# A change to a kernel

A Trainium2 kernel in raw Bass. Each change is traced through the code before it is run; then its result is given, and at the end why.

## The inputs

From the reference program:

~~~python
kernel_name = 'mk_adaln_d1_jaxref_r4_5ee368'
~~~

The reference program's inputs, by name, type and shape:

~~~text
L0_attn_x: float32 [4, 512, 512]
L0_attn_wq: float32 [512, 3072]
L0_attn_wkv_a: float32 [512, 192]
L0_attn_wkv_b: float32 [128, 4096]
L0_attn_wo: float32 [2048, 512]
L0_ffn_wa: float32 [512, 16]
L0_ffn_rg: float32 [16, 512, 256]
L0_ffn_rgb: float32 [16, 256]
L0_ffn_rw1: float32 [16, 512, 256]
L0_ffn_rb1: float32 [16, 256]
L0_ffn_rw2: float32 [16, 256, 512]
L0_ffn_rb2: float32 [16, 512]
L0_ffn_sg: float32 [2, 512, 256]
L0_ffn_sgb: float32 [2, 256]
L0_ffn_sw1: float32 [2, 512, 256]
L0_ffn_sb1: float32 [2, 256]
L0_ffn_sw2: float32 [2, 256, 512]
L0_ffn_sb2: float32 [2, 512]
L0_c: float32 [4, 512]
L0_wmod: float32 [512, 3072]
~~~

## The kernel

This version passes the check below. Parts that the changes do not touch are left out, as marked.

~~~python
from contextlib import ExitStack
import numpy as np
import concourse.bass as bass
from concourse import mybir
ALU = mybir.AluOpType
ACT = mybir.ActivationFunctionType
AX = mybir.AxisListType
F32 = mybir.dt.float32
F32R = mybir.dt.float32r
BF16 = mybir.dt.bfloat16
I32 = mybir.dt.int32
U32 = mybir.dt.uint32
B, S, D = 4, 512, 512
H, NOPE, ROPE, VD, LORA = 16, 128, 64, 128, 128
E, SH, F = 16, 2, 256
P = 128
DC = D // P
FC = F // P
TB = S // P
# ... lines 20 to 25 left out
TOP = 2
PB = P
NBLK = (B * S * TOP - E) // PB + E
# ... lines 29 to 33 left out
    def __init__(self, eng, sem, base=0):
        self.eng, self.sem, self.base, self.n = eng, sem, base, 0
# ... lines 36 to 41 left out
class Kernel:
    def __init__(self, nc, ctx, ins, out):
# ... lines 44 to 54 left out
        self.mhl_d = d("mhl_d", [H // 2, P, 2, 2, D], F32)
        self.w1s_d = d("w1s_d", [NE, P, DC, 2, 2 * F], F32)
        self.w2s_d = d("w2s_d", [NE, P, FC, 2, D], F32)
# ... lines 58 to 64 stand in the diff
    def ps(self, name, shape, dt, ctx):
        return ctx.enter_context(self.nc.psum_tensor(name, shape, dt))
    def sem(self, name):
        self.sems.append(self.nc.alloc_semaphore(name=name))
        return self.sems[-1]
# ... lines 70 to 81 left out
class Front:
    def __init__(self, K, ctx):
        sb = lambda n, s, d: K.sb(n, s, d, ctx)
# ... lines 85 to 94 left out
    def stats(self, nc, dve, b, x, seen):
# ... lines 96 to 101 left out
        dve.sem_inc(self.step_v, 1)
# ... lines 103 to 106 left out
        nc.vector.tensor_scalar(self.ve[:, :], self.mv[:, :, 1], EPS, None, ALU.add).then_inc(self.var_ok, 1)
    def norm(self, nc, dve, b, x):
        dve.wait_ge(self.rstd_ok, b + 1)
        for t in range(TB):
            m = nc.vector.tensor_scalar(x[:, t], x[:, t], self.mv[:, t, 0:1], self.rs[:, t:t + 1], ALU.subtract, ALU.mult)
# ... lines 112 to 115 left out
class Batch:
# ... lines 117 to 129 left out
        self.K = K
    def load_w(self, sp, g, u):
        sp.dma_start(self.wqk[:, u].rearrange("p s c n -> p (s c n)").bitcast(F32),
                     self.K.wqk_d[bass.ds(g % H, 1)].rearrange("a p s c n -> p (a s c n)")).then_inc(self.w_in[u], 16)
    def load_q(self, sp, g, u):
        sp.dma_start(self.qpe[:, u].bitcast(F32), self.K.qpe_d.rearrange("b g (h r) k n -> (b g h) (r k) n", r=HALF)[bass.ds(g, 1)]
                     .rearrange("a p n -> p (a n)")).then_inc(self.q_in[u], 16)
    def raw(self, sp, b, e, q, shared):
        g_, w_, d_ = ("sg", "sw1", "sw2") if shared else ("rg", "rw1", "rw2")
        one = bass.ds(e, 1)
# ... lines 140 to 154 left out
        sb = lambda n, s, d: K.sb(n, s, d, ctx)
# ... lines 156 to 167 left out
def stage_front(K, N, X, A, W, modcol):
# ... lines 169 to 181 left out
    with ExitStack() as ctx:
        sb = lambda n, s, d: K.sb(n, s, d, ctx)
# ... lines 184 to 191 left out
        hf = N.acc[:, 0:2]
        cf = N.acc[:, 2]
        kr = N.acc[:, 3]
        qc = N.t[:, :, :].rearrange("p (a b) n -> p a b n", a=2)
        qr = N.h[:, :, :].rearrange("p (a b) n -> p a b n", a=2)
        tab = N.rows
        cs, csg = N.t[0:B, 0], N.t[0:B, 1]
        maskf = N.acc[:, 3, 0:P]
# ... lines 200 to 225 left out
        def sync(sp):
# ... lines 227 to 287 left out
            sp.dma_start(N.rows[:, :, :], K.ins["c_rope"].rearrange("a p n -> p a n")).then_inc(t_in, 16)
# ... lines 289 to 332 left out
        def gpsimd(pool):
            def add(b, g):
                pool.wait_ge(q_rd, b * NG + g + 3)
                nc.gpsimd.tensor_tensor(qr[:, g % 2, 0], qc[:, 0, 0], qc[:, 1, 1], ALU.subtract)
                nc.gpsimd.tensor_tensor(qr[:, g % 2, 1], qc[:, 0, 1], qc[:, 1, 0], ALU.add).then_inc(rot, 1)
# ... lines 338 to 355 left out
        def scalar(act):
# ... lines 357 to 392 left out
            for u in range(2):
                act.sem_inc(out_h[u], 16)
                act.sem_inc(out_q[u], 16)
            act.sem_inc(out_k, KST)
            act.sem_inc(out_c, 16)
# ... lines 398 to 442 left out
        def vector(dve):
# ... lines 444 to 451 left out
            def h_whole_low(b, c):
                v = b % 2
                dve.wait_ge(h_hi, b * DC + c + 1)
                nc.vector.tensor_scalar(hf[:, c % 2], px[:, c % 2], mc[:, v, 1, c:c + 1], mc[:, v, 0, c:c + 1],
                                        ALU.mult, ALU.add).then_inc(h_full, 1)
# ... lines 457 to 464 left out
            def mod_row(v):
# ... lines 466 to 469 left out
                if v == 4:
                    nc.vector.tensor_scalar(m, pr, 1.0, None, ALU.add).then_inc(mod_ev, 1)
# ... lines 472 to 482 left out
                dve.sem_inc(mod_ok, 1)
# ... lines 484 to 486 left out
            def rope_key(b):
# ... lines 488 to 491 left out
                nc.vector.tensor_tensor(qc[0:ROPE, 1, 0], pc[ROPE:P, 1], tab[ROPE:P, 3], ALU.mult).then_inc(k_rd, 1)
                dve.wait_ge(k_rd, b + 2)
                nc.vector.tensor_tensor(kr, qc[:, 0, 0], qc[:, 1, 0], ALU.add).then_inc(k_rot, 1)
# ... lines 495 to 508 left out
            dve.sem_inc(q_rd, 2)
            for credit in (r_lo, k_rd, rot):
                dve.sem_inc(credit, 1)
            dve.wait_ge(silu, 1)
            nc.vector.tensor_tensor(csg, csg, cs, ALU.mult).then_inc(silu, 1)
# ... lines 514 to 528 left out
            nc.vector.tensor_scalar(W.mrow[:, 1], pm[0:B], 1.0, None, ALU.add).then_inc(row_ok, 1)
# ... lines 530 to 677 left out
class SecondNorm:
    def __init__(self, K, ctx):
        self.K = K
        sb = lambda n, s, d: K.sb(n, s, d, ctx)
        self.acc = sb("n_acc", [P, TB, D], F32)
        self.x = sb("n_x", [P, TB, D], F32)
        self.t = sb("n_t", [P, TB, D], F32)
        self.h_w = sb("n_h", [P, TB, RW], F32)
        self.rows_w = sb("n_rows", [P, 4, RW], F32)
        self.h, self.rows = self.h_w[:, :, 0:D], self.rows_w[:, :, 0:D]
# ... lines 688 to 697 left out
        self.h2_out, self.base_out, self.xs_zero = s("n_h2_out"), s("n_base_out"), s("n_xs_zero")
        self.named = s("n_named")
    def prepare(self, pool):
# ... lines 701 to 710 left out
        nc.gpsimd.memset(self.acc[:, :, :], 0.0).then_inc(self.acc_used, 1)
# ... lines 712 to 717 left out
        K = self.K
# ... lines 719 to 721 left out
    def steps(self, pool, b, n, base, freed=None, ready=None):
        K, nc, tt = self.K, self.K.nc, self.K.nc.gpsimd.tensor_tensor
# ... lines 724 to 726 left out
        def tiles(out, a, b_, op, sem):
            for i in range(0, TB, size):
                ins = tt(out[:, i:i + size], a[:, i:i + size], b_(i), op)
                if sem is ch.sem:
                    ins.then_inc(sem, 1)
                    ch.n += 1
            if sem is ch.sem:
# ... lines 734 to 738 left out
        tiles(t, self.acc, row(0), ALU.mult, ch.sem)
        if freed is None:
            nc.gpsimd.memset(self.acc[:, :, :], 0.0).then_inc(self.acc_used, 1)
        else:
            pool.sem_inc(freed, 1)
# ... lines 744 to 746 left out
        for i in range(TB):
            nc.gpsimd.tensor_scalar(self.h[:, i], self.x[:, i], self.mv[:, i, 0:1], self.rs[:, i:i + 1],
                                    ALU.subtract, ALU.mult).then_inc(ch.sem, 1)
            ch.n += 1
        pool.wait_ge(ch.sem, ch.base + ch.n)
        tiles(h, h, row(2), ALU.mult, ch.sem)
        tiles(h, h, row(1), ALU.add, ch.sem)
        if ready is None:
            pool.dma_start(K.h2_d[b * S:(b + 1) * S].rearrange("(t p) n -> p t n", p=P), h[:, :, :]).then_inc(self.h2_out, 16)
        else:
            pool.sem_inc(ready, 1)
        tiles(t, h, lambda i: self.b2[:, :].unsqueeze(1).broadcast_to([P, size, D]), ALU.add, ch.sem)
        tiles(x, x, row(3), ALU.mult, ch.sem)
        tiles(base, x, tile_of(t), ALU.add, ch.sem)
# ... lines 761 to 764 left out
    def stats(self, dve, n, fresh=True):
# ... lines 766 to 770 left out
        dve.sem_inc(self.step, 1)
# ... lines 772 to 774 left out
        nc.vector.tensor_scalar(self.ve[:, :], self.mv[:, :, 1], EPS, None, ALU.add).then_inc(self.var_ok, 1)
def stage_attention(K, N, X, A, front, rotated, mask_z):
# ... lines 777 to 784 left out
    with ExitStack() as ctx:
        sb = lambda n, s, d: K.sb(n, s, d, ctx)
# ... lines 787 to 797 left out
        acc = N.acc
# ... lines 799 to 861 left out
        with nc.Block() as block:
            @block.sync
            def _(sp):
# ... lines 865 to 867 left out
                def load_m(n, v):
                    sp.dma_start(mh[:, v].rearrange("p u s n -> p (u s n)").bitcast(F32),
                                 K.mhl_d[bass.ds(n % PAIRS, 1)].rearrange("a p u s n -> (a p) (u s n)")).then_inc(mh_in[v], 16)
                def keep(b, e, q):
                    one, o = bass.ds(e, 1), q % 2 * (D // 2)
# ... lines 873 to 926 left out
            def _(pool):
# ... lines 928 to 946 left out
                pool.sem_inc(landed_h, 1)
                pool.wait_ge(b_in[1], 32)
                pool.sem_inc(landed, 1)
                for r in range(0, NBLK, TB):
# ... lines 951 to 960 stand in the diff
                    if b + 1 < B:
                        pool.wait_ge(qp, H * b)
# ... lines 963 to 965 left out
                    pool.sem_inc(landed_c, 1)
                    if b + 1 < B:
                        pool.wait_ge(h_in[(b + 1) % 2], 16 * (b // 2 + 1))
                        pool.sem_inc(landed_h, 1)
                        pool.wait_ge(b_in[(b + 1) % 2], 32 * (b // 2 + 1))
                        pool.sem_inc(landed, 1)
# ... lines 972 to 980 left out
            def _(act):
# ... lines 982 to 993 left out
                def o_high(g, n, s, fresh):
                    act.wait_ge(pv, g + 1)
                    if not fresh:
                        act.wait_ge(ot, n * 4 - 3)
                    nc.scalar.activation(oT[:, s, 0], psY[:, :], ACT.Copy).then_inc(o_hi, 1)
                def p_high(g):
                    for k, (src, dst, _) in enumerate(groups):
                        act.wait_ge(pt, g * 3 + k + 1)
                        nc.scalar.activation(pT[:, 0, dst], src, ACT.Copy).then_inc(p_hi, 1)
# ... lines 1003 to 1025 left out
                for b in range(2):
                    act.sem_inc(ws_out[b], 32)
# ... lines 1028 to 1032 left out
            def _(dve):
                front_vector(dve)
                for landed_ in (landed_h, landed, landed_c):
                    dve.sem_inc(landed_, 1)
                for credit in (o_lo, p_lo):
                    dve.sem_inc(credit, 1)
                dve.sem_inc(ac, TB)
# ... lines 1040 to 1042 left out
                def softmax(g, between):
                    for i in range(TB):
                        dve.wait_ge(sc, g * 4 + max(i + 1, 2))
                        dve.sem_inc(step_d, 1)
                        w = (i + 1) * P
                        nc.vector.tensor_tensor_reduce(out=pr[i], in0=score[i][:, 0:w], in1=mask[:, S - w:S], scale=-1.0,
                                                       scalar=3e38, op0=ALU.add, op1=ALU.min,
# ... lines 1050 to 1053 left out
                def q_low(g):
                    dve.wait_ge(q_hi, g + 1)
                    nc.vector.scalar_tensor_tensor(out=qT[:, 1], in0=psX[:, :], scalar=SCALE, in1=qT[:, 0].bitcast(F32),
                                                   op0=ALU.mult, op1=ALU.subtract).then_inc(q_lo, 1)
# ... lines 1058 to 1060 left out
                def p_low(g):
                    for k, (src, dst, _) in enumerate(groups):
                        dve.wait_ge(p_hi, g * 3 + k + 1)
                        nc.vector.tensor_tensor(pT[:, 1, dst], src, pT[:, 0, dst].bitcast(F32), ALU.subtract).then_inc(p_lo, 1)
# ... lines 1065 to 1067 left out
                def add_out(n, t, src=psZ[:, :]):
# ... lines 1069 to 1072 left out
                    nc.vector.tensor_tensor(acc[:, t], src, acc[:, t], ALU.add).then_inc(ac, 1)
                def pair(n, v, early, last, phase, norm):
                    for u in range(2):
# ... lines 1076 to 1091 left out
                        if norm is not None:
# ... lines 1093 to 1101 left out
            def _(pe):
                def qproj(g, u, transposed):
# ... lines 1104 to 1106 left out
                    h_ = lambda c, s: hT[:, bass.ds((g // H) % 2, 1), c, s].rearrange("p a n -> p (a n)")
                    split3(nc, psX[:, :], [(wqk[:, u, 0, c], wqk[:, u, 1, c], h_(c, 0), h_(c, 1))
                                           for c in range(DC)]).then_inc(qp, 1)
                def scores(g, u):
# ... lines 1111 to 1113 left out
                    for i in range(TB):
# ... lines 1115 to 1117 left out
                        k_ = lambda src, s: src[:, bass.ds((g // H) % 2, 1), s, 0:w].rearrange("p a n -> p (a n)")
# ... lines 1119 to 1136 left out
                def transposes(g):
                    pe.wait_ge(nr, g * 4 + 4)
                    for k, (dst, _, parts) in enumerate(groups):
                        for j, o in parts:
                            for i in range(j, TB):
                                m = nc.tensor.transpose(dst[:, o + (i - j) * P:o + (i - j + 1) * P],
                                                        pr[i][:, j * P:(j + 1) * P], K.ident[:, :])
                        m.then_inc(pt, 1)
                def output(n, v, t, dst=psZ[:, :], ahead=0):
# ... lines 1146 to 1149 left out
                    split3(nc, dst, [(oT[:, v * 2 + u, 0, q], oT[:, v * 2 + u, 1, q], mh[:, v, u, 0], mh[:, v, u, 1])
# ... lines 1151 to 1170 left out
                pe.sem_inc(ot, 1)
# ... lines 1172 to 1177 left out
def stage_ffn(K, N):
    nc = K.nc
    NU = SH * FC
    LAST = B - 1
    RS = 3
    XS = 4
    NS = E + E * E + NBLK + P
    JL = NBLK // XS
    with ExitStack() as ctx:
        sb = lambda n, s, d, c=ctx: K.sb(n, s, d, c)
# ... lines 1188 to 1193 left out
        got = ring1[:, 0:RS].rearrange("p r c s n -> p (r c s) n").bitcast(F32)
        ys = sb("s_y", [P, 2, D], F32)
        with ExitStack() as own:
            lt = sb("s_lt", [2 * E, S], F32, own)
        oh = sb("s_oh", [P, XS, P], F32R)
        with ExitStack() as own:
            hx = sb("s_hx", [P, 2, TB, RW], F32, own)
        with ExitStack() as own:
            xT = sb("s_xT", [P, 2, 2, DC, PB], F32R, own)
            eT = sb("s_eT", [P, 2, 2, FC, PB], F32R, own)
            bs = sb("s_bs", [P, 2, 2 * F], F32R, own)
        at = sb("s_at", [P, 2 * TB, D], F32)
        sb("s_tail", [P, 2 * TB * EXT], F32)
        bst = lt[0:2 * SH, 0:F]
        bT = sb("s_bT", [P, FC, 2 * SH], F32)
        waf = sb("s_waf", [P, DC, E], F32)
# ... lines 1210 to 1216 stand in the diff
        sel = sb("s_sel", [P, NBLK], F32)
        row = sb("s_row", [P, 2], F32)
        tri, ones = sb("s_tri", [P, P], BF16), sb("s_ones", [P, P], BF16)
        mb = sb("s_mb", [P, NT, E], BF16)
        m1, m2, mt = sb("s_m1", [P, NT], F32), sb("s_m2", [P, NT], F32), sb("s_mt", [P, NT], F32)
        cnti = sb("s_cnti", [P, 2, E], I32)
        nb, first, base = sb("s_nb", [P, E], F32), sb("s_first", [P, E], F32), sb("s_base", [P, E], F32)
        bef = sb("s_bef", [P, 2, NBLK], F32)
        bt = N.acc
        small = N.rows[:, 0, 0:NS]
        trif = N.rows[:, 1, 0:P]
        braw = N.rows[0:48, 2:4]
        xg = N.rows_w
        free = N.t[:, :, :].rearrange("p t n -> p (t n)")
        wide = lambda n: free[:, n * NT * E:(n + 1) * NT * E].rearrange("p (t e) -> p t e", e=E)
# ... lines 1232 to 1238 stand in the diff
        blk = small[:, E + E * E:E + E * E + NBLK]
# ... lines 1240 to 1246 stand in the diff
        px = K.ps("s_px", [P, S], F32, ctx)
        pl = K.ps("s_pl", [P, S], F32, ctx)
        pr, pn = pl[:, 0:NT * E], pl[:, NT * E:NT * E + E]
        py = pl[:, 0:FC * PB]
        pgf = pg[:, :, :, :].rearrange("p a b n -> p (a b) n")
        sem = lambda n: K.sem("s_" + n)
        many = lambda n, c: [K.sem(f"s_{n}{i}") for i in range(c)]
        hx_in, sw1_in, sw2_in, wa_in = many("hx_in", 2), many("sw1_in", SH), many("sw2_in", SH), sem("wa_in")
        bt_in, bt_out, c_in, br_in = sem("bt_in"), sem("bt_out"), sem("c_in"), sem("br_in")
# ... lines 1256 to 1260 left out
        sh_o, base_ok = sem("sh_o"), sem("base_ok")
        dch, sig, mb_ok, ranks, zero = sem("dch"), sem("sig"), sem("mb_ok"), sem("ranks"), sem("zero")
        pos_ok, tab_ok = sem("pos_ok"), sem("tab_ok")
        xs_out = many("xs_out", B)
        pre1_in, pre2_in, rw1_in, rw2_in = many("pre1_in", RS), many("pre2_in", RS), many("rw1_in", RS), many("rw2_in", RS)
        landed1, landed2 = sem("landed1"), sem("landed2")
        x_in, tr, x_hi, x_lo = many("x_in", XS), sem("tr"), sem("x_hi"), sem("x_lo")
# ... lines 1268 to 1277 stand in the diff
        def blocks(eng, step):
            for u in range(XS):
                step(0, u)
            with eng.Fori(1, JL - 1) as j:
                for u in range(XS):
                    step(j, u)
            for j in (JL - 1, JL):
                for u in range(XS):
                    if j * XS + u < NBLK:
                        step(j, u)
        def left(j, u, n):
# ... lines 1289 to 1296 stand in the diff
                def rows(b, s):
                    sp.dma_start(hx[:, s, :, 0:D], K.h2_d[b * S:(b + 1) * S].rearrange("(t p) n -> p t n", p=P)).then_inc(hx_in[s], 16)
                def weights(dst1, dst2, e, s1, s2):
                    if dst1 is not None:
                        sp.dma_start(dst1.rearrange("p c s n -> p (c s n)").bitcast(F32),
                                     K.w1s_d[e].rearrange("p c s n -> p (c s n)")).then_inc(s1, 16)
                    if dst2 is not None:
                        sp.dma_start(dst2.rearrange("p f s n -> p (f s n)").bitcast(F32),
                                     K.w2s_d[e].rearrange("p f s n -> p (f s n)")).then_inc(s2, 16)
                def sums(b):
# ... lines 1307 to 1313 stand in the diff
                sp.dma_start(bst[SH:2 * SH], K.ins["L0_ffn_sb1"]).then_inc(wa_in, 16)
                weights(w1[:, 0], None, E, sw1_in[0], None)
                rows(1, 1)
                sp.wait_ge(x_t, DC)
                rows(2, 0)
                weights(w1[:, 1], None, E + 1, sw1_in[1], None)
                for e in range(SH):
                    weights(None, w2[:, e], E + e, None, sw2_in[e])
                sp.wait_ge(acc_free, 1)
                sums(0)
# ... lines 1324 to 1330 stand in the diff
                for p in (0, 32):
                    for n, (name, o) in enumerate((("rgb", 0), ("rb1", F))):
# ... lines 1333 to 1335 left out
                sp.wait_ge(bt_out, 16)
                sums(1)
# ... lines 1338 to 1340 left out
                rows(0, 0)
                keep(1)
                sp.wait_ge(bt_out, 32)
                sums(2)
# ... lines 1345 to 1347 left out
                for b in range(B):
                    sp.dma_start(gb4[:, b], K.mod_d[b:b + 1, 0:D].broadcast_to([P, D])).then_inc(g4_in, 16)
# ... lines 1350 to 1353 left out
                sp.sem_inc(landed1, 1)
                sp.wait_ge(pre2_in[0], 16)
                sp.sem_inc(landed2, 1)
                keep(2)
                for e in range(1, RS):
                    sp.wait_ge(pre1_in[e], 16)
                    sp.sem_inc(landed1, 1)
                    sp.wait_ge(pre2_in[e], 16)
                    sp.sem_inc(landed2, 1)
                sp.wait_ge(tab_ok, 1)
                sp.sem_inc(step_p, 1)
                def expert(e, i, s):
                    sp.wait_ge(oo, sp.value_load(lead[0:1, bass.ds(e - 2, 1)], min_val=1, max_val=NBLK))
                    sp.sem_inc(step_p, 1)
                    sp.dma_start(ring1[:, s].rearrange("p c s n -> p (c s n)").bitcast(F32),
                                 K.w1s_d[bass.ds(e, 1)].rearrange("a p c s n -> (a p) (c s n)")).then_inc(rw1_in[s], 16)
                    sp.dma_start(ring2[:, s].rearrange("p f s n -> p (f s n)").bitcast(F32),
                                 K.w2s_d[bass.ds(e, 1)].rearrange("a p f s n -> (a p) (f s n)")).then_inc(rw2_in[s], 16)
                    sp.wait_ge(rw1_in[s], i * 16)
                    sp.sem_inc(landed1, 1)
                    sp.wait_ge(rw2_in[s], i * 16)
                    sp.sem_inc(landed2, 1)
                with sp.Fori(1, E // RS) as i:
                    for s in range(RS):
# ... lines 1378 to 1388 stand in the diff
                sp.wait_ge(o_out, 16 * NT)
            @block.gpsimd
            def _(pool):
# ... lines 1392 to 1394 left out
                pool.sem_inc(base3, 1)
                def spread(b, src):
                    for t in range(TB):
                        for k in range(TOP):
                            n = b * TB + t
                            pool.indirect_dma_start(out=K.xs_d, out_offset=bass.IndirectOffsetOnAxis(ap=pos[:, k, n:n + 1], axis=0),
                                                    in_=src[:, t], in_offset=None).then_inc(xs_out[b], 16)
# ... lines 1402 to 1410 left out
                for b in range(B):
                    pool.wait_ge(xs_out[b], 16 * TB * TOP)
# ... lines 1413 to 1421 stand in the diff
                load_x(2, 2)
                load_x(3, 3)
                pool.wait_ge(last_out, 16)
                pool.wait_ge(bt_out, 16 * LAST)
                def step(j, u):
                    k = j * XS + u
                    if left(j, u, XS):
                        pool.wait_ge(meta_ok, k + 1)
                        pool.sem_inc(step_q, 1)
# ... lines 1431 to 1443 stand in the diff
                def h_high(b, c):
                    act.wait_ge(x_t, turn(c, b) + 1)
                    nc.scalar.activation(hT[:, b, c, 0], spot(c, b), ACT.Copy).then_inc(h_hi, 1)
                def logits(b):
                    act.wait_ge(lg, b + 1)
                    src = px if b == LAST else po[:, 0]
# ... lines 1450 to 1493 left out
                def one_hot(k, u):
                    nc.scalar.activation(oh[:, u], sel[:, bass.ds(k, 1)].broadcast_to([P, P]), ACT.Copy).then_inc(oh_ok, 1)
# ... lines 1496 to 1507 left out
                def step(j, u):
                    k = j * XS + u
                    if left(j, u, 1):
                        if past(j, u, 1):
                            act.wait_ge(fo, k)
                        x_high(k + 1, u + 1)
                    if past(j, u, 2):
                        act.wait_ge(oo, k - 1)
                    if left(j, u, 2):
                        one_hot(k + 2, (u + 2) % XS)
# ... lines 1518 to 1520 left out
                    if not past(j, u, 1):
# ... lines 1522 to 1524 left out
                act.wait_ge(oo, NBLK)
# ... lines 1526 to 1529 left out
            def _(dve):
                over = lambda a: a.unsqueeze(2).broadcast_to([P, NT, E])
                under = lambda a: a.unsqueeze(1).broadcast_to([P, NT, E])
                tt_, v = nc.vector.tensor_tensor, nc.vector
                ch = Chain(dve, dch)
                def h_low(b, c):
                    dve.wait_ge(h_hi, turn(c, b) + 1)
                    tt_(hT[:, b, c, 1], spot(c, b), hT[:, b, c, 0].bitcast(F32), ALU.subtract).then_inc(h_lo, 1)
                def times(b, m):
# ... lines 1539 to 1541 left out
                    v.scalar_tensor_tensor(out=ys[:, m % 2], in0=pg[:, m % 2, 1], scalar=bT[:, m % FC, SH + m // FC:SH + m // FC + 1],
                                           in1=ys[:, m % 2], op0=ALU.add, op1=ALU.mult).then_inc(y_ok, 1)
                def y_low(b, m):
                    dve.wait_ge(y_hi, b * NU + m + 1)
                    tt_(yT[:, m, 1], ys[:, m % 2], yT[:, m, 0].bitcast(F32), ALU.subtract).then_inc(y_lo, 1)
                def update(b, t):
                    n = b * TB + t
                    dst = bt[:, t] if b < LAST else N.x[:, t]
                    if t == 0:
# ... lines 1551 to 1557 stand in the diff
                    if hot is oh1:
                        dve.wait_ge(c_in, 48)
                        dve.wait_ge(sig, 1)
                        ch.after(v.tensor_copy(tri[:, :], trif))
                    ch.after(v.tensor_reduce(m[:, :], af, AX.X, ALU.max))
                    ch.after(tt_(t1, af, over(m[:, :]), ALU.is_equal))
                    ch.after(tt_(t1, t1, under(rev), ALU.mult))
                    ch.after(v.tensor_reduce(mt[:, :], t1, AX.X, ALU.max))
                    ch.after(tt_(hot, t1, over(mt[:, :]), ALU.is_equal))
                    ch.after(v.tensor_scalar(ext[:, :, 1 if hot is oh1 else 2], mt[:, :], -1.0, float(E), ALU.mult, ALU.add))
                    if hot is oh1:
                        flat = lambda a: a.rearrange("p t e -> p (t e)")
                        ch.after(v.scalar_tensor_tensor(out=flat(af), in0=flat(hot), scalar=-2.0, in1=flat(af),
                                                        op0=ALU.mult, op1=ALU.add))
                    else:
                        tt_(mb[:, :, :], oh1, oh2, ALU.add).then_inc(mb_ok, 1)
                def bases():
                    dve.wait_ge(ranks, 1)
                    ch.after(v.tensor_scalar(cnti[:, 0], pn, 1.0, float(PB - 1), ALU.max, ALU.add))
                    ch.after(v.tensor_scalar(cnti[:, 1], cnti[:, 0], PB.bit_length() - 1, None, ALU.logical_shift_right))
                    ch.after(v.tensor_copy(nb[:, :], cnti[:, 1]))
                    ch.after(tt_(tt, before, nb[:, :].unsqueeze(1).broadcast_to([P, E, E]), ALU.mult))
                    ch.after(v.tensor_reduce(first[:, :], tt, AX.X, ALU.add))
                    ch.after(v.tensor_scalar(base[:, :], first[:, :], float(PB), None, ALU.mult))
                    ch.after(tt_(rank, pr.rearrange("p (t e) -> p t e", e=E), under(base[:, :]), ALU.add))
                def places():
                    for k, hot in enumerate((oh1, oh2)):
                        ch.after(tt_(t1, rank, hot, ALU.mult))
                        ch.after(v.tensor_reduce(mt[:, :], t1, AX.X, ALU.add))
                        ch.after(v.tensor_copy(pos[:, k], mt[:, :]))
                    for b, dst in ((2, hx[:, 0]), (1, hx[:, 1]), (LAST, N.h_w)):
                        label(b, dst)
                    dve.sem_inc(pos_ok, 1)
                def label(b, dst):
                    ch.after(v.tensor_copy(dst[:, :, D:RW], ext[:, b * TB:(b + 1) * TB]))
                def shares():
                    ch.after(tt_(mt[:, :], m1[:, :], m2[:, :], ALU.add))
                    ch.after(v.reciprocal(mt[:, :], mt[:, :]))
                    ch.after(tt_(ext[:, :, 3], m1[:, :], mt[:, :], ALU.mult))
                    ch.after(tt_(ext[:, :, 4], m2[:, :], mt[:, :], ALU.mult))
                    ch.after(v.tensor_scalar(ext[:, :, 0], count[:, 0:NT], float(P), row[:, 0:1], ALU.mult, ALU.add))
                def spans():
                    ch.after(v.tensor_copy(lead[:, :], first[:, :]))
                    ch.after(tt_(first[:, :], first[:, :], nb[:, :], ALU.add))
                    ch.after(tt_(cmp, first[:, :].unsqueeze(1).broadcast_to([P, NBLK, E]),
                                 blk.unsqueeze(2).broadcast_to([P, NBLK, E]), ALU.is_le))
                def tables():
                    ch.after(v.tensor_reduce(bef[:, 0], cmp, AX.X, ALU.add))
                    ch.after(v.tensor_reduce(bef[:, 1], cmp[:, :, RS - 1::RS], AX.X, ALU.add))
                    ch.after(v.tensor_scalar(bef[:, 0], bef[:, 0], float(E - 1), None, ALU.min))
                    ch.after(v.tensor_scalar(be1[:, :], bef[:, 0], 1.0, None, ALU.add))
                    ch.after(v.scalar_tensor_tensor(out=slot[:, :], in0=bef[:, 1], scalar=-float(RS), in1=bef[:, 0],
                                                    op0=ALU.mult, op1=ALU.add))
                    ch.after(v.tensor_scalar(row[:, 1:2], row[:, 0:1], -32.0, None, ALU.add))
# ... lines 1612 to 1614 left out
                    dve.sem_inc(tab_ok, 1)
                v.memset(wa[:, :, 2 * E:P].bitcast(U32), 0).then_inc(wa_zero, 1)
                tt_(two[:, :], K.ident[0:2 * E, 0:E], K.ident[0:2 * E, E:2 * E], ALU.add)
# ... lines 1618 to 1620 left out
                tt_(wa[:, :, E:2 * E], waf[:, :, :], wa[:, :, 0:E].bitcast(F32), ALU.subtract).then_inc(wa_ok, 1)
                dve.wait_ge(bias_t, 1)
                v.tensor_copy(bT[:, :, :], po[:, 0, 0:FC * 2 * SH].rearrange("p (f a) -> p f a", f=FC)).then_inc(bias_ok, 1)
# ... lines 1624 to 1647 left out
                for m in range(NU):
# ... lines 1649 to 1655 left out
                    elif m == 3:
# ... lines 1657 to 1659 left out
                        dve.sem_inc(ext_ok, 1)
# ... lines 1661 to 1668 left out
                def x_low(k, u):
                    dve.wait_ge(x_hi, k + 1)
                    tt_(xT[:, u % 2, 1], px[:, :].rearrange("p (c n) -> p c n", c=DC), xT[:, u % 2, 0].bitcast(F32),
                        ALU.subtract).then_inc(x_lo, 1)
# ... lines 1673 to 1689 stand in the diff
                        dve.wait_ge(bs_hi, 1)
                        tt_(bs[32:32 + E], braw[32:32 + E],
                            eT[32:32 + E].rearrange("p u s f n -> p u (s f n)").bitcast(F32), ALU.subtract).then_inc(bs_ok, 1)
# ... lines 1693 to 1695 left out
                def step(j, u):
                    k = j * XS + u
                    if left(j, u, 1):
                        x_low(k + 1, u + 1)
# ... lines 1700 to 1732 stand in the diff
                    n = turn(c, b)
                    if n >= 6:
                        pe.wait_ge(h_lo, n - 1)
# ... lines 1736 to 1739 left out
                def router(b):
# ... lines 1741 to 1743 left out
                    dst = px[:, :] if b == LAST else po[:, 0]
                    for c in range(DC):
                        for s_ in range(2):
                            m = nc.tensor.matmul(dst, wa[:, c], hT[:, b, c, s_], start=c + s_ == 0, stop=c + s_ == DC)
# ... lines 1748 to 1754 left out
                def first_(b, m, a, done):
# ... lines 1756 to 1764 left out
                    split3(nc, pg[:, m % 2, a], [(w1[:, e, c, 0, o], w1[:, e, c, 1, o], hT[:, b, c, 0], hT[:, b, c, 1])
                                                 for c in range(DC)]).then_inc(done, 1)
                def second(b, t):
                    i = b * TB + t
                    if i >= 2:
                        pe.wait_ge(base_ok, i - 1)
# ... lines 1771 to 1775 left out
                    split3(nc, po[:, t % 2], [(yT[:, m, 0, q], yT[:, m, 1, q], w2[:, m // FC, m % FC, 0], w2[:, m // FC, m % FC, 1])
                                              for m in range(NU)]).then_inc(sh_o, 1)
                def part(b, t, ms):
                    for m in ms:
                        q = slice(t * P, (t + 1) * P)
                        o, y, w = po[:, t % 2], yT[:, m, :, q], w2[:, m // FC, m % FC]
# ... lines 1782 to 1785 left out
                def first_two(b):
                    if b == LAST:
                        pe.wait_ge(yo_ok, NBLK)
                    for t in range(2):
                        pe.wait_ge(base_ok, b * TB + t - 1)
# ... lines 1791 to 1810 left out
                for f in range(FC):
                    m = nc.tensor.transpose(po[:, 0, f * 2 * SH:(f + 1) * 2 * SH], bst[:, f * P:(f + 1) * P],
# ... lines 1813 to 1856 left out
                def trans(k, j, u):
                    pe.wait_ge(x_in[u % XS], j * 16 + 16)
                    if past(j, u % XS, 1):
                        pe.wait_ge(x_lo, k)
                    for c in range(DC):
                        m = nc.tensor.transpose(px[:, c * P:(c + 1) * P], xg[:, u % XS, c * P:(c + 1) * P], K.ident[:, :])
                    m.then_inc(tr, 1)
                def expert(k):
                    return pe.value_load(be1[0:1, bass.ds(k, 1)], min_val=1, max_val=E)
                def place(k):
                    return pe.value_load(slot[0:1, bass.ds(k, 1)], min_val=0, max_val=RS - 1)
                def gated(k, u, e, s):
# ... lines 1869 to 1871 left out
                    w = lambda c, i: ring1[:, bass.ds(s, 1), c, i].rearrange("p a n -> p (a n)")
                    for c in range(DC):
# ... lines 1874 to 1876 left out
                        if c == 1 and k + 1 < NBLK:
                            ahead = expert(k + 1)
                        elif c == 2 and k + 1 < NBLK:
                            ahead = (ahead, place(k + 1))
# ... lines 1881 to 1883 left out
                def out(k, u, e, s):
                    pe.wait_ge(landed2, e)
                    pe.wait_ge(e_lo, k + 1)
                    w = lambda f, i: ring2[:, bass.ds(s, 1), f, i].rearrange("p a n -> p (a n)")
                    for f in range(FC):
                        nc.tensor.matmul(po[:, u % 2], eT[:, u % 2, 0, f], w(f, 0), start=f == 0, stop=False)
                        nc.tensor.matmul(po[:, u % 2], eT[:, u % 2, 0, f], w(f, 1), start=False, stop=False)
                        nc.tensor.matmul(po[:, u % 2], eT[:, u % 2, 1, f], w(f, 0), start=False, stop=False)
                    nc.tensor.matmul(po[:, u % 2], oh[:, u], bs[:, 1], start=False, stop=True).then_inc(oo, 1)
                def step(k, e, s, old):
# ... lines 1894 to 1897 left out
                    if k >= 3:
                        pe.wait_ge(yo_ok, k - 2)
# ... lines 1900 to 1914 left out
                pe.wait_ge(base_ok, LAST * TB)
                pe.sem_inc(step_e, 1)
# ... lines 1917 to 1920 left out
                pe.wait_ge(yo_ok, NBLK - 2)
# ... lines 1922 to 1928 left out
def program(nc, ins, out):
    with ExitStack() as ctx:
        K = Kernel(nc, ctx, ins, out)
        K_N = ExitStack()
        with K_N:
            N = SecondNorm(K, K_N)
# ... lines 1935 to 1972 left out
~~~

## The check

Each version is built for the chip and then run in the instruction-level simulator with its race detector on. The run must end, and the outputs must be finite and agree with the reference within bounds. A version can fail by a data race, a semaphore race, a deadlock, NaN or inf, wrong values, a read of memory that it has not written, or a refusal by the build. The simulator fills memory that was never written with NaN and refuses most reads of bytes that still belong to an earlier tile. The race detector takes semaphore waits and drains, with what follows from them, as order. Queue order serves between TensorE's matmuls and transposes, except in the row-tile case below; on another engine it does not order a compute instruction's write after an earlier compute instruction's read, whatever the distance. It also counts as data races, when nothing orders them, two engines on one PSUM bank and 32-partition quadrant, reads included; two matmuls from different row tiles of one tiling mode into one bank and quadrant; and two Pool instructions in which different Q7 cores both read or both write the same 16 partitions, the cores being counted from each operand's start partition. A wait on an engine's compute instruction covers its earlier compute instructions. Most reads of SBUF or PSUM bytes last written under another tensor's name are refused, padding included.

## Change 1, to the kernel above

~~~diff
--- before.py
+++ after.py
@@ -58,7 +58,7 @@
         self.base_d = d("base_d", [B, TB, P, D], F32)
         self.h2_d = d("h2_d", [B * S, D], F32)
         self.xs_d = d("xs_d", [NBLK * PB, RW], F32)
-        self.acc_d = d("acc_d", [B * S + NBLK * PB, D], F32)
+        self.acc_d = [d(f"acc{n}_d", [B * S + NBLK * PB, D], F32) for n in range(2)]
         self.ident = self.sb("ident", [P, P], F32)
     def sb(self, name, shape, dt, ctx=None):
         return (ctx or self.ctx).enter_context(self.nc.sbuf_tensor(name, shape, dt))
@@ -951,10 +951,12 @@
                     n = min(TB, NBLK - r)
                     pool.wait_ge(pv, 4 + r // TB)
                     if r:
-                        pool.wait_ge(N.xs_zero, 16 * (r // TB))
+                        pool.wait_ge(N.xs_zero, 16 * (r // TB + min(r // TB, B)))
                         N.chain.after(nc.gpsimd.tensor_scalar(N.h_w[:, :, D:D + 1], N.h_w[:, :, D:D + 1], float(TB * P), None, ALU.add))
                     pool.dma_start(K.xs_d[r * P:(r + n) * P].rearrange("(t p) n -> p t n", p=P), N.h_w[:, 0:n]).then_inc(N.xs_zero, 16)
-                pool.wait_ge(N.xs_zero, 16 * (-(-NBLK // TB)))
+                    if r // TB < B:
+                        pool.dma_start(K.acc_d[1][r * P:(r + TB) * P].rearrange("(t p) n -> p t n", p=P), N.h[:, :, :]).then_inc(N.xs_zero, 16)
+                pool.wait_ge(N.xs_zero, 16 * (-(-NBLK // TB) + B))
                 for b in range(1, B):
                     pool.wait_ge(pv, H * b)
                     load_c(b)
@@ -1210,7 +1212,7 @@
         wa = sb("s_wa", [P, DC, P], F32R)
         two = sb("s_two", [2 * E, E], F32)
         ext = sb("s_ext", [P, NT, EXT], F32)
-        own, dest = sb("s_own", [P, XS, 4], F32), sb("s_dest", [P, XS], I32)
+        own, dest = sb("s_own", [P, XS, 5], F32), sb("s_dest", [P, XS], I32)
         pos = sb("s_pos", [P, TOP, NT], I32)
         be1, slot = sb("s_be1", [P, NBLK], I32), sb("s_slot", [P, NBLK], I32)
         lead = sb("s_lead", [P, E], I32)
@@ -1232,7 +1234,7 @@
         af, oh1, oh2, t1, rank = (wide(n) for n in range(5))
         tt = free[:, 5 * NT * E:5 * NT * E + E * E].rearrange("p (e f) -> p e f", f=E)
         cmp = free[:, 0:NBLK * E].rearrange("p (k e) -> p k e", e=E)
-        yo = N.t[:, 0:2]
+        yo = N.acc
         y2 = N.t[:, 3].rearrange("p (u f) -> p u f", u=2)
         rev = small[:, 0:E]
         before = small[:, E:E + E * E].rearrange("p (e f) -> p e f", f=E)
@@ -1240,7 +1242,7 @@
         count = small[:, NS - P:NS]
         mine = bef[:, 0]
         gb4 = N.h
-        turns = [*range(10), 12, 10, 11, 13, 14, 15]
+        turns = [*range(9), 12, 9, 13, 10, 14, 11, 15]
         done = lambda t: at[:, t] if t < 2 * TB else (N.acc if t < LAST * TB else N.x)[:, t % TB]
         pg = K.ps("s_pg", [P, 2, 2, S], F32, ctx)
         po = K.ps("s_po", [P, 2, D], F32, ctx)
@@ -1268,10 +1270,10 @@
         bs_zero, bs_hi, bs_ok, oh_ok = sem("bs_zero"), sem("bs_hi"), sem("bs_ok"), sem("oh_ok")
         fo, eg, em, et, e_hi, e_lo = sem("fo"), sem("eg"), sem("em"), sem("et"), sem("e_hi"), sem("e_lo")
         step_e, step_p, step_q = sem("step_e"), sem("step_p"), sem("step_q")
-        oo, yo_ok, y_out = sem("oo"), sem("yo_ok"), many("y_out", 2)
+        oo, yo_ok, y_out = sem("oo"), sem("yo_ok"), many("y_out", XS)
         a_in, g4_in = many("a_in", B), sem("g4_in")
         ext_ok, meta_ok, mch, last_out = sem("ext_ok"), sem("meta_ok"), sem("mch"), sem("last_out")
-        o_ok, o_out = sem("o_ok"), sem("o_out")
+        o_ok, o_out, cch, placed = sem("o_ok"), sem("o_out"), sem("cch"), sem("placed")
         N.sems("s_")
         turn = lambda c, b: b * DC + c
         spot = lambda c, b: po[:, 1] if b and c % 2 else (px[:, :] if b else pgf[:, c])
@@ -1289,8 +1291,7 @@
             return not isinstance(j, int) or j * XS + u + n < NBLK
         def past(j, u, n):
             return not isinstance(j, int) or j * XS + u >= n
-        tiles_m = [[], [0, 1, 2], [3, 4, 5], [6, 7]]
-        tiles_t = [[8, 9], [10, 11], [], []]
+        tiles_m = [[], [0, 1], [2, 3, 4], [5, 6, 7]]
         with nc.Block() as block:
             @block.sync
             def _(sp):
@@ -1307,7 +1308,7 @@
                     sp.dma_start(bt[:, :, :], K.base_d[b].rearrange("t p n -> p t n")).then_inc(bt_in, 16)
                 def keep(b):
                     sp.wait_ge(base_ok, b * TB + TB)
-                    sp.dma_start(K.acc_d[b * S:(b + 1) * S].rearrange("(t p) n -> p t n", p=P), bt[:, :, :]).then_inc(bt_out, 16)
+                    sp.dma_start(K.acc_d[0][b * S:(b + 1) * S].rearrange("(t p) n -> p t n", p=P), bt[:, :, :]).then_inc(bt_out, 16)
                 rows(0, 0)
                 sp.dma_start(waf[:, :, :], K.ins["L0_ffn_wa"].rearrange("(c p) e -> p c e", p=P)).then_inc(wa_in, 16)
                 sp.dma_start(bst[0:SH], K.ins["L0_ffn_sgb"]).then_inc(wa_in, 16)
@@ -1324,7 +1325,7 @@
                 sp.wait_ge(up, NU)
                 weights(ring1[:, 0], ring2[:, 0], 0, pre1_in[0], pre2_in[0])
                 sp.wait_ge(base3, 1)
-                sp.dma_start(K.acc_d[LAST * S:B * S].rearrange("(t p) n -> p t n", p=P), N.x[:, :, :]).then_inc(last_out, 16)
+                sp.dma_start(K.acc_d[0][LAST * S:B * S].rearrange("(t p) n -> p t n", p=P), N.x[:, :, :]).then_inc(last_out, 16)
                 sp.dma_start(small, K.ins["c_small"].broadcast_to([P, NS])).then_inc(c_in, 16)
                 sp.dma_start(row[:, 0:1], K.ins["c_row"]).then_inc(c_in, 16)
                 sp.dma_start(trif, K.ins["c_const"][2]).then_inc(c_in, 16)
@@ -1378,11 +1379,12 @@
                         expert(i * RS + s, i, s)
                 for e in range(E // RS * RS, E):
                     expert(e, e // RS, e % RS)
-                for v in range(2):
-                    sp.wait_ge(y_out[v], 16 * ((NBLK - v + 1) // 2))
-                for b in range(B):
-                    sp.dma_start(got[:, b * TB:(b + 1) * TB] if b < LAST else N.x[:, :, :], K.acc_d[b * S:(b + 1) * S].rearrange("(t p) n -> p t n", p=P)
-                                 ).then_inc(a_in[b], 16)
+                for n in (1, 0):
+                    for u in (n, n + 2):
+                        sp.wait_ge(y_out[u], 16 * ((NBLK - u + 3) // 4))
+                    for b in (0, 1, LAST, 2):
+                        dst = got[:, (n * LAST + b) * TB:(n * LAST + b + 1) * TB] if b < LAST else (N.x, N.t)[n][:, :, :]
+                        sp.dma_start(dst, K.acc_d[n][b * S:(b + 1) * S].rearrange("(t p) n -> p t n", p=P)).then_inc(a_in[b], 16)
                 for i, t in enumerate(turns):
                     sp.wait_ge(o_ok, i + 1)
                     sp.dma_start(K.out[t // TB, (t % TB) * P:(t % TB + 1) * P, :], done(t)).then_inc(o_out, 16)
@@ -1413,9 +1415,9 @@
                 pool.wait_ge(tab_ok, 1)
                 def load_x(k, u):
                     pool.dma_start(xg[:, u], K.xs_d[bass.ds(k * PB, PB), :]).then_inc(x_in[u], 16)
-                def place(v, u):
-                    pool.indirect_dma_start(out=K.acc_d, out_offset=bass.IndirectOffsetOnAxis(ap=dest[:, u:u + 1], axis=0),
-                                            in_=yo[:, v], in_offset=None, compute_op=ALU.add).then_inc(y_out[v], 16)
+                def place(n, u):
+                    pool.indirect_dma_start(out=K.acc_d[n], out_offset=bass.IndirectOffsetOnAxis(ap=dest[:, u:u + 1], axis=0),
+                                            in_=yo[:, u], in_offset=None, compute_op=ALU.add).then_inc(y_out[u], 16)
                 load_x(0, 0)
                 load_x(1, 1)
                 pool.wait_ge(bs_ok, 1)
@@ -1431,13 +1433,14 @@
                         load_x(k + XS, u)
                     if past(j, u, 1):
                         pool.wait_ge(yo_ok, k)
-                        if past(j, u, 2):
-                            pool.wait_ge(y_out[u % 2], 16 * (j * 2 + u // 2))
+                        if past(j, u, 3):
+                            pool.wait_ge(y_out[(u + 1) % XS], j * 16 + (16 if u == 3 else 0))
+                        pool.sem_inc(placed, 1)
                         pool.sem_inc(step_q, 1)
                         place((u + 1) % 2, (u + 3) % XS)
                 blocks(pool, step)
                 pool.wait_ge(yo_ok, NBLK)
-                pool.wait_ge(y_out[NBLK % 2], 16 * (NBLK // 2))
+                pool.wait_ge(y_out[(NBLK - 3) % XS], 16 * ((NBLK - 3) // XS + 1))
                 place((NBLK - 1) % 2, (NBLK - 1) % XS)
             @block.scalar
             def _(act):
@@ -1551,7 +1554,7 @@
                         if b < LAST:
                             dve.wait_ge(bt_in, 16 * b + 16)
                         else:
-                            dve.wait_ge(a_in[LAST], 16)
+                            dve.wait_ge(a_in[LAST], 32)
                     dve.wait_ge(sh_o, n + 1)
                     tt_(dst, po[:, t % 2], dst, ALU.add).then_inc(base_ok, 1)
                 def best(m, hot):
@@ -1673,17 +1676,18 @@
                 def meta(k, u):
                     info = lambda i, n: xg[:, u, D + i:D + i + n]
                     tt_(own[:, u, 0:2], info(1, 2), mine[:, bass.ds(k, 1)].broadcast_to([P, 2]), ALU.is_equal).then_inc(mch, 1)
-                    v.tensor_copy(dest[:, u:u + 1], info(0, 1))
+                    v.tensor_copy(own[:, u, 4:5], info(0, 1))
                     dve.wait_ge(mch, k * 2 + 1)
                     tt_(own[:, u, 2:4], own[:, u, 0:2], info(3, 2), ALU.mult).then_inc(mch, 1)
                     dve.wait_ge(mch, k * 2 + 2)
                     tt_(own[:, u, 2:3], own[:, u, 2:3], own[:, u, 3:4], ALU.add).then_inc(meta_ok, 1)
-                def rows(k, j, u, fresh):
+                def rows(k, u, n):
                     dve.wait_ge(oo, k + 1)
                     dve.wait_ge(meta_ok, k + 1)
-                    if not fresh:
-                        dve.wait_ge(y_out[u % 2], j)
-                    v.tensor_scalar(yo[:, u % 2], po[:, u % 2], own[:, u % XS, 2:3], None, ALU.mult).then_inc(yo_ok, 1)
+                    if n is not None:
+                        dve.wait_ge(placed, n)
+                    v.tensor_copy(dest[:, u:u + 1], own[:, u, 4:5])
+                    v.tensor_scalar(yo[:, u], po[:, (u + 2) % 2], own[:, u, 2:3], None, ALU.mult).then_inc(yo_ok, 1)
                 for t in range(TB):
                     update(2, t)
                     if t == 0:
@@ -1700,33 +1704,46 @@
                     dve.wait_ge(eg, k + 1)
                     tt_(y2[:, u % 2], pg[:, u % 2, 0, F:2 * F], y2[:, u % 2], ALU.mult).then_inc(em, 1)
                     if past(j, u, 1):
-                        rows(k - 1, (j * 2 + (u - 1) // 2) * 16, (u + 3) % XS, not past(j, u, 3))
+                        rows(k - 1, (u + 3) % XS, j * XS + u - 2 if past(j, u, XS) else None)
                     dve.wait_ge(e_hi, k + 1)
                     tt_(eT[:, u % 2, 1], py.rearrange("p (f n) -> p f n", f=FC), eT[:, u % 2, 0].bitcast(F32),
                         ALU.subtract).then_inc(e_lo, 1)
                     if left(j, u, 1):
                         meta(k + 1, (u + 1) % XS)
+                dve.wait_ge(bt_out, 16 * LAST)
                 blocks(dve, step)
-                rows(NBLK - 1, (NBLK - 1) // 2 * 16, (NBLK - 1) % XS, False)
-                def scaled(ts):
+                rows(NBLK - 1, (NBLK - 1) % XS, NBLK - 2)
+                done_n = [0]
+                def sums(ts):
                     for t in ts:
-                        if t % TB == 0 and t < LAST * TB:
-                            dve.wait_ge(a_in[t // TB], 16)
-                        if t >= LAST * TB:
-                            dve.wait_ge(base_ok, t + 1)
-                        tt_(done(t), done(t) if t >= LAST * TB else got[:, t], gb4[:, t // TB], ALU.mult).then_inc(o_ok, 1)
+                        dve.wait_ge(a_in[t // TB], 32)
+                        tt_(done(t), got[:, t], got[:, LAST * TB + t], ALU.add).then_inc(cch, 1)
+                    for t in ts:
+                        done_n[0] += 1
+                        dve.wait_ge(cch, done_n[0])
+                        tt_(done(t), done(t), gb4[:, t // TB], ALU.mult).then_inc(o_ok, 1)
+                def final(t):
+                    dve.wait_ge(base_ok, LAST * TB + t + 1)
+                    tt_(N.x[:, t], N.x[:, t], gb4[:, LAST], ALU.mult).then_inc(o_ok, 1)
                 dve.wait_ge(g4_in, 16 * B)
                 for m in range(NU):
                     times(LAST, m)
                     y_low(LAST, m)
-                    scaled(tiles_m[m])
+                    sums(tiles_m[m])
+                dve.wait_ge(a_in[LAST], 32)
                 for t in range(TB):
+                    tt_(N.x[:, t], N.x[:, t], N.t[:, t], ALU.add).then_inc(cch, 1)
+                done_n[0] += TB
+                for t in range(TB):
+                    if t == 0:
+                        dve.wait_ge(cch, done_n[0])
                     update(LAST, t)
-                    if t < 2:
-                        if t:
-                            scaled([12])
-                        scaled(tiles_t[t])
-                scaled([13, 14, 15])
+                    if t == 0:
+                        sums([8])
+                    else:
+                        final(t - 1)
+                        sums([8 + t])
+                final(TB - 1)
             @block.tensor
             def _(pe):
                 def x_trans(b, c):
~~~

### Trace

1. The hunks, in order.
 - `acc_d` becomes a list of two DRAM tensors.
 - Attention stage, pool: four more DMAs write `N.h` into `acc_d[1]`, counted on `xs_zero`.
 - `own` grows from 4 to 5 columns.
 - `yo` moves from `N.t[:, 0:2]` to `N.acc` (four slots). `turns` is reordered.
 - `y_out` becomes four semaphores; `cch` and `placed` are new.
 - `keep` and `last_out` write `acc_d[0]`.
 - SP tail: two rounds of loads, `n=1` then `n=0`, into `got`, `N.x` and `N.t`.
 - Pool: `place(n, u)` with new waits and `placed`.
 - DVE: `a_in[LAST]` to 32, index through `own[..4]`, new `rows`, a `bt_out` wait, new tail sums.

2. Constants: NBLK = (4096-16)//128 + 16 = 31 + 16 = 47. Blocks are k = 0..46, XS = 4, JL = 11. `own` grows by 16 bytes a partition, too little to sum without the hidden total.

3. Zeroing of `acc_d[1]`. Trips are r = 0,4,..,44, twelve in all; r//4 < 4 holds for four, covering rows 0..2047 = B*S. At r=4 the wait is 32, matching two DMAs; at r=16 it is 16*(4+4)=128, matching eight; at the end 16*16=256, matching sixteen. The `tensor_scalar` touches column D only, outside `N.h`. The pool queue that later accumulates has made the final wait itself. The zero content of `N.h` rests on omitted `prepare` lines, and `xs_d` is filled from those bytes too. Closed on the printed counts.

4. Does `yo = N.acc` collide with `bt = N.acc`? Update(2,t) writes `bt` and `keep(2)` reads it. `dve.wait_ge(bt_out, 16 * LAST)` = 48 requires all three keeps to finish before the first `rows`. `keep(2)` needs `base_ok` 12, which comes from updates earlier on DVE, so no cycle appears there.

5. Slot reuse in blocks. Pool step k places block k-1 in slot (u+3)%4, tensor (k-1)%2. Before that it waits for `y_out[(u+1)%XS]`, the slot of block k-3. For k=3 (j=0,u=3): slot 0, value 16, block 0. For k=4 (j=1,u=0): slot 1, value 16, block 1. For k=46 (j=11,u=2): slot 3, value 176, eleven blocks up to 43. So accumulates into one tensor are one at a time, as the Trainium skill's DMA page requires. Blocks k-1 and k-2 go to different tensors. The last place is block 46, slot 2, tensor 0; it waits for `y_out[0]` 192, block 44. Correct.

6. `rows(k-1, ...)` waits `placed >= k-2`, so block k-5, the previous user of the slot, has landed. At k=5 that is `placed` 3, and pool step 3 waited for block 0. The tail waits 45, giving block 42, slot 2. `dest` is rewritten under the same wait, and `yo_ok` on the following instruction covers it.

7. Is `own` overwritten too early? `meta(k+1)` rewrites the slot read by `rows(k-3)`. `placed >= k-2` in step k implies that pool saw `yo_ok` k-2, so `rows(k-3)` is complete. At k=3 there is no `placed` wait, but `oo` 3 needs block 2's output, and PE's `yo_ok, k - 2` wait stands for that po bank reuse, giving `yo_ok` 1. The read of `own[..4]` in `rows` follows `meta_ok` k+1, which covers the copy. Closed.

8. SP tail counts: u=1 gives 49//4 = 12, u=3 gives 11, u=0 gives 12, u=2 gives 12. Blocks per slot are 12,12,12,11 for slots 0,1,2,3. They match. Both rounds add to `a_in[b]`, and every DVE wait is 32.

9. The `n=1` round starts while block 46 may still be running: it needs only `y_out[1]` and `y_out[3]`, whose last block is 45. What does block 46 still use?
 - `got[:, 12:24]` lies in the second half of ring slot 1 and in slot 2. Block 46 always has expert 15 by the `min` with E-1, and slot = 15 - 3*5 = 0. Block 45's weight reads precede `oo` 46. No clash.
 - `N.t[:, :, :]` contains `y2 = N.t[:, 3]`, the gated activations. That region is live in block 46.

10. Follow `y2` of block 46. DVE writes it in step 46 with `.then_inc(em, 1)`, then runs `rows(45)`, giving `yo_ok` 46. Pool step 46 waits that value and places block 45; it completes `y_out[1]` = 192; SP then issues the write of `acc_d[1]` into `N.t`. The DVE write is covered, as an earlier DVE instruction. PE must still read `y2[:, 0]` after `em` 47 to transpose it into `py`, which `e_hi` and `e_lo` consume. The chain reaches PE through `oo` 46, the end of block 45's output.

11. Is that transpose ordered before `oo` 46? PE's body for step 46 is partly left out. The printed parts are `def step(k, e, s, old)` and `if k >= 3: pe.wait_ge(yo_ok, k - 2)`. That wait is the guard of po bank (k-1)%2, last used by block k-3, so out(k-1) runs inside step k. DVE agrees: it puts `rows(k-1)`, which waits for `oo` k, between `em` of k and the `e_hi` wait of k. This suggests out(k-1) filling the time while `y2` of k is made, with the transposes after it. In that order nothing from the transposes of block 46 reaches `y_out[1]`. If the transposes came first, `oo` 46 would cover them.

12. Does some other SP wait cover them? SP's earlier waits are `oo` values from `lead[e-2]` for weights, and the weight landings; none concerns `et`, `e_hi` or `e_lo`. The wait for `y_out[2]` (block 46) would, but stands in the `n=0` round, after the `N.t` load. The old code loaded nothing into `N.t`, and waited for both `y_out` parities before any load. So the overlap is new.

13. The rest of the tail. `cch` is 8 after `sums` for m=1..3, 12 after four adds, then 13..16. `o_ok` order is 0..8,12,9,13,10,14,11,15, equal to `turns`. `N.acc` tiles 8..11 are written after `a_in[2]` 32, which follows all `y_out` waits. `update(LAST, 0)` follows `cch` 12. All close.

14. Weighing: the counts and parity are consistent throughout. The one opening is SP's DMA write of `N.t` row 3 against PE's read of block 46's `y2`. The printed waits give no order except through `oo` 46, and the placement of out(k-1) suggests that the transposes come after it. A race report there is the likeliest outcome. The remaining doubt is the omitted PE body.

Verdict before the run: it fails with a data race (chance of passing: 34 in 100).

### Result

The version failed with a data race.

~~~text
RaceCondition: Single-core race (core 0)
WRITE(n_t) without proper synchronization with prior op READ(n_t) which is PE instruction #6788, but this WRITE is only synchronized with PE instructions through #6787. The current op is SDMA packets on HWDGE queue of SP (qSPDynamicHW) engines 0,1,2,3,4,5,6,7,8,9,10,11,12,13,14,15 (#730 on engine 0).
Prior Instruction I-17217 :  PE Matmult wait:S[s_em]>=47 out=[dt.float32@s_pl_set:[[512, 128], [1, 128]]] in=[dt.float32@ident_set:[[128, 128], [1, 128]], dt.float32@n_t_set+1536:[[2048, 128], [1, 128]]] start_tensor_calc=True stop_tensor_calc=True is_transpose=True tile_size=(128, 128) tile_position=(0, 0) 
Current Instruction I-9401 :  SP DMACopy out=[dt.float32@n_t_set:[[2048, 128], [512, 4], [1, 512]]] in=[dt.float32@acc1_d_set+786432:[[512, 128], [65536, 4], [1, 512]]] queue=qSPDynamicHW mode=Copy oob_is_err=True cce_op=AluOpType.bypass single_packet=False ant_dge_precooked=True  update:S[s_a_in3]+=16
~~~

## Trying a fix

Steps 10 and 14 found it: PE #6788, waiting `s_em` 47, reads `y2` at `n_t` byte 1536 within the SP load's range, whose order reaches PE only through #6787. The load needs block 46's end; `oo` at `NBLK` supplies it, leaving the `got` loads early.

~~~diff
--- before.py
+++ after.py
@@ -1385,4 +1385,6 @@
                     for b in (0, 1, LAST, 2):
                         dst = got[:, (n * LAST + b) * TB:(n * LAST + b + 1) * TB] if b < LAST else (N.x, N.t)[n][:, :, :]
+                        if n and b == LAST:
+                            sp.wait_ge(oo, NBLK)
                         sp.dma_start(dst, K.acc_d[n][b * S:(b + 1) * S].rearrange("(t p) n -> p t n", p=P)).then_inc(a_in[b], 16)
                 for i, t in enumerate(turns):
~~~

`oo` 47 comes from the last matmul of block 46, which follows PE's reads of `y2` and, through `e_lo` 47, the writes of that block to it. SP has landed every weight by then, so PE needs nothing more from it to reach `oo` 47 and no cycle forms. The `a_in` counts stay at 32. The first two `got` loads passed before the report; the third writes ring slot 2, while block 46 uses slot 0. The unrun tail sums are the remaining risk. Chance of passing: 86 in 100.

The patched version passed the check.

The run confirms that the wait closes the race and that the tail behind it passes; the patched version was not run on a chip. It cures the fault. The call of `out` for block 46 and the ScalarE step that gives `e_hi` stand in left-out lines, so the try's order of PE's reads before `oo` 47 rests in part on them; the pass bears it out. It gives up the overlap of block 46's end with the `N.t` load and, as `LAST` precedes 2, with one `got` load, which writes ring slot 2.

The try's "`n_t` byte 1536" is wrong: 1536 counts elements. "leaving the `got` loads early" holds for two of that round's three.

## Why change 1 failed

The rule comes from the check: a wait on an engine's compute instruction covers its earlier compute instructions, so a wait that descends from `oo` 46 says nothing of what PE does afterwards. Before the change no load wrote `N.t` in the tail, and SP loaded nothing there until both `y_out` parities had reached their last blocks.

On a chip nothing orders the pair either. The Trainium skill's DMA page gives about 2 µs of fixed cost for a DMA, and the transpose's operand is soon ready, so corruption is unlikely but not excluded.

The trace in hindsight. The verdict was right, and for the real cause, which steps 9 to 12 worked out. Step 11 rested on left-out PE lines and inferred that block 45's output precedes block 46's transposes; the report bears that out. Step 3 left the zero content of `N.h` to omitted lines, and step 7 leaned on the place of `yo_ok, k - 2` in PE's step; the patched version keeps both unchanged and passes. The trace named no second fault, and the run showed none.

To carry over. When a tail load is moved ahead of the last block's completion, list the bytes that the load writes and that the block still reads or writes on any engine, and check that the shortened wait reaches those accesses and not just the previous block's output.
